# A change to a kernel

A Trainium2 kernel in raw Bass. Each change is traced through the code before it is run; then its result is given, and at the end why.

## The inputs

From the reference program:

~~~python
kernel_name = 'mk_adaln_ffn_d1_seqx_r4_c4f3bc'
~~~

The reference program's inputs, by name, type and shape:

~~~text
x: float32 [8, 256, 512]
cond_2048: float32 [8, 512]
L0_cond_W_ih: float32 [512, 1536]
L0_cond_W_hh: float32 [512, 1536]
L0_cond_b_ih: float32 [1536]
L0_cond_b_hh: float32 [1536]
L0_ffn_w_gate: float32 [512, 8]
L0_ffn_w_gate_up: float32 [8, 512, 512]
L0_ffn_w_down: float32 [8, 256, 512]
L0_ffn_w_sh_gate_up: float32 [512, 2048]
L0_ffn_w_sh_down: float32 [1024, 512]
~~~

## The kernel

This version passes the check below.

~~~python
from contextlib import ExitStack
import numpy as np
import concourse.bass as bass
from concourse import mybir
ALU = mybir.AluOpType
ACT = mybir.ActivationFunctionType
AX = mybir.AxisListType
F32 = mybir.dt.float32
F16 = mybir.dt.float16
U32 = mybir.dt.uint32
U8 = mybir.dt.uint8
P = 128
B, T, D = 8, 256, 512
KC = 4
E = 8
TB = 32
NBLK = T // TB
N = TB * B
SUB = 16
CH = 2048
NCHUNK = 24
A_SH = 2.0 ** -64
A_RT = 2.0 ** -74
CB = 1024.0
QUOTA = 3700.0
QUOTA_F = 3150.0
CATCH_UP = 3600.0
WINDOW_0 = 2500.0
WINDOW = 2000.0
WINDOW_A = 2600.0
EARLY = 9
LOAD_STEPS = 4
X_STEPS = 3
WINDOW_S = 2900.0
NEV = 4
BLOCKS = [(32 * k, 32) for k in range(8)]
class Flow:
    def __init__(self, nc, ctx):
        self.nc, self.ctx = nc, ctx
        self.q = {k: [] for k in ("pe", "dve", "act", "sp")}
        self.count = {}
        self.sems = {}
    def sem(self, name):
        self.sems[name] = self.ctx.enter_context(self.nc.semaphore(name))
        self.count[name] = 0
        return name
    def op(self, eng, fn, waits=(), post=None, by=1):
        if post is not None:
            self.count[post] += by
        self.q[eng].append((tuple(w for w in waits if w is not None), fn, post, by))
        return (post, self.count[post]) if post is not None else None
    def play(self, eng, e):
        met = {}
        for waits, fn, post, by in self.q[eng]:
            need = {}
            for s, v in waits:
                need[s] = max(need.get(s, 0), v)
            for s, v in need.items():
                if met.get(s, 0) < v:
                    e.wait_ge(self.sems[s], v)
                    met[s] = v
            ins = fn(e)
            if post is not None:
                ins.then_inc(self.sems[post], by)
def adaln_ffn(nc, x, h0, wih, whh, bih, bhh, wr, wgu, wd, ident, iota, y):
    with ExitStack() as ctx:
        f = Flow(nc, ctx)
        def psum(name):
            return ctx.enter_context(nc.psum_tensor(name, [P, 512], F32))
        arena = ctx.enter_context(nc.sbuf_tensor("arena", [P, 212800], U8))
        gi_d = nc.dram_tensor("gi_scratch", [NBLK, P, 12, N], F32)
        def view(off, n, dt):
            size = 2 if dt == F16 else 4
            return arena[:, off:off + n * size].bitcast(dt)
        psG = psum("psG")
        psM = psum("psM")
        psU = [psum("psU0"), psum("psU1")]
        psD = [psum(f"psD{i}") for i in range(4)]
        SHIFT = 2
        W_HH, W_GU, W_D = 0, 12, 60
        W_IH = 72
        X_MAX = W_GU + SHIFT + 16
        D_MAX = W_GU + SHIFT + 32
        U0 = 87 * CH
        def raw(slot, n):
            return view(slot * CH, n * 512, F32)
        def half(slot, part):
            return view(slot * CH + part * 1024, 512, F16)
        gi_2 = view(U0 + 8192, 3072, F32).rearrange("p (s f n) -> p s f n", s=2, f=12)
        hb = [view(U0 + 4096 * k, 2048, F16).rearrange("p (s c n) -> p s c n", s=2, c=KC) for k in range(2)]
        gi = [view(U0 + 8192 + 6144 * k, 1536, F32).rearrange("p (f n) -> p f n", f=12) for k in range(2)]
        xy = view(U0 + 20480, 1024, F32).rearrange("p (c n) -> p c n", c=KC)
        xp_raw = U0 + 20480
        XS = [U0 + 4096, U0 + 24576]
        ev = [view(o, 256, F32) for o in (71 * CH, 71 * CH + 1024, 86 * CH, 86 * CH + 1024)]
        X = [view(o, 256, F32) for o in (U0 + 24576, U0 + 25600, 86 * CH)]
        AH = [view(o, 512, F16).rearrange("p (s n) -> p s n", s=2) for o in (U0 + 26624, U0 + 27648, 86 * CH + 1024)]
        g0 = U0 + 28672
        Tt = view(g0, 576, F32).rearrange("p (f m) -> p f m", f=12)
        g0 += 2304
        Hs, zh, qq, zc, nc1 = [view(g0 + 128 * k, 32, F32) for k in range(5)]
        h0f = qq
        g0 += 640
        Uv = view(g0, 96, F32)
        g0 += 384
        c0 = g0
        idf = view(c0, 128, F32)
        idh = view(c0 + 512, 128, F16)
        sc = view(c0 + 768, 32, F32)
        iot = view(c0 + 896, 8, F32)
        bi = view(c0 + 928, 12, F32)
        bh = view(c0 + 976, 12, F32)
        bs = view(c0 + 1024, 12, F32)
        wr_h = view(c0 + 1072, 64, F16).rearrange("p (s n) -> p s n", s=2)
        hst = [view(c0 + 1200 + 256 * k, 128, F16).rearrange("p (c q n) -> p c q n", q=4, c=KC) for k in range(2)]
        mx = view(c0 + 1712, 48, F32)
        gcol = view(c0 + 1904, 16, F32)
        rt = view(c0 + 1968, 128, F32)
        wr_raw = rt[:, 0:32]
        cmb = view(c0 + 2480, 32, F16).rearrange("p (t s e) -> p t s e", t=2, s=2)
        idx = view(c0 + 2544, 16, U32)
        assert c0 + 2608 <= 212800
        for n_ in ("ld_i", "ld_a", "ld_x0", "ld_x1", "ld_ih0", "ld_ih1", "ld_hh0", "ld_hh1", "ld_e0", "ld_e1", "ld_l0", "ld_l1",
                   *(f"ld_gu{q}" for q in range(6)), *(f"ld_d{q}" for q in range(3)), "ld_gi0",
                   "ld_gi1", "ld_xy", "ld_xp", "st_y", "prep_v", "prep_a", "prep_p", "gi_p", "gi_a",
                   "gru_p", "gru_v", "gru_a", "ffn_p", "ffn_v", "ffn_a"):
            f.sem(n_)
        for k in range(NEV):
            f.sem(f"st_gi{k}")
        def ld(out, in_, post, *waits):
            return f.op("sp", lambda e: e.dma_start(out, in_), waits, post, 16)
        def pv(fn, *waits):
            return f.op("dve", fn, waits, "prep_v")
        def pa(fn, *waits):
            return f.op("act", fn, waits, "prep_a")
        def col(k):
            return sc[:, k:k + 1]
        (PX0, PIH, PHH, PR, PH, PX1, PX, PGU, PD) = range(9)
        SX0, SIH, SHH, SR, SH_, SX1, SX, SGU, SD = range(10, 19)
        (C_SH, C_TR, C_TN, C_GI0, C_GI1, C_GI, C_IR, C_MIR, C_TG, C_OUT, C_T0, C_T1) = range(20, 32)
        def piece(w, dst, first, n, sem, *waits):
            return ld(raw(dst, n), w[:, 512 * first:512 * (first + n)], sem, *waits)
        v_xp, v_xs, v_gi_piece, v_st = {}, {}, {}, {}
        now, at = [-X_STEPS], {}
        def load_xp(p):
            at[("x", p)] = now[0] + X_STEPS
            v_xp[p] = ld(view(xp_raw, 1024, F32), x[:, 1024 * p:1024 * (p + 1)], "ld_xp", v_xs.get(p - 1))
        v_i = ld(idf, ident, "ld_i")
        load_xp(0)
        v_ihl = [piece(wih, W_IH + SHIFT + 6 * q, 6 * q, 6, f"ld_ih{q}") for q in range(2)]
        v_hhl = [piece(whh, W_HH + SHIFT + 6 * q, 6 * q, 6, f"ld_hh{q}") for q in range(2)]
        for out, src in ((h0f, h0), (wr_raw, wr), (iot, iota), (bi, bih), (bh, bhh)):
            v_a = ld(out, src, "ld_a")
        def rowmax(out, in_, *waits):
            return pv(lambda e: e.tensor_reduce(out, in_, AX.X, ALU.max, apply_absolute_value=True), *waits)
        def rowsum(out, in_, *waits):
            return pa(lambda e: e.activation(in_, in_, ACT.Abs, accum_out=out), *waits)
        def spread(k0, nk, *dep):
            v = f.op("pe", lambda e: e.matmul(psM[0:nk, 0:128], gcol[:, k0:k0 + nk], idf[:, :], start=True, stop=True),
                     (*dep, v_i), "prep_p")
            v = pv(lambda e: e.tensor_reduce(mx[0:nk, 40:41], psM[0:nk, 0:128], AX.X, ALU.max), v)
            v = f.op("pe", lambda e: e.matmul(psM[:, 0:nk], mx[0:nk, 40:41].broadcast_to([nk, 128]), idf[0:nk, 0:nk],
                                              start=True, stop=True), (v,), "prep_p")
            return pv(lambda e: e.tensor_scalar(sc[:, k0:k0 + nk], psM[:, 0:nk], 2.0 ** -40, None, ALU.max), v)
        def floors(k0, nk, v):
            bits = sc[:, k0:k0 + nk].bitcast(U32)
            v = pv(lambda e: e.tensor_scalar(bits, bits, 0x7F800000, None, ALU.bitwise_and), v)
            v = pv(lambda e: e.reciprocal(sc[:, 10 + k0:10 + k0 + nk], sc[:, k0:k0 + nk]), v)
            return pv(lambda e: e.tensor_scalar(sc[:, 10 + k0:10 + k0 + nk], sc[:, 10 + k0:10 + k0 + nk],
                                                2.0 ** 14, None, ALU.mult), v)
        def prod(out, a, b, k, v):
            return pv(lambda e: e.scalar_tensor_tensor(out=col(out), in0=col(a), scalar=k, in1=col(b),
                                                       op0=ALU.mult, op1=ALU.mult), v)
        v_z = [pv(lambda e, k=k: e.memset(hst[k], 0.0)) for k in range(2)][-1]
        v_x0 = rowmax(gcol[:, PX0:PX0 + 1], view(xp_raw, 1024, F32), v_xp[0])
        rowmax(mx[:, 41:42], raw(W_IH + SHIFT, 6), v_ihl[0])
        v_ihm = pa(lambda e: e.activation(raw(W_D + 1, 3), raw(W_IH + SHIFT + 9, 3), ACT.Abs, accum_out=mx[:, 42:43]), v_ihl[1])
        v = rowmax(mx[:, 43:44], raw(W_IH + SHIFT + 6, 3), v_ihl[1])
        v = rowmax(gcol[:, PIH:PIH + 1], mx[:, 41:44], v, v_ihm)
        v = spread(PX0, 2, v)
        v_sc = floors(PX0, 2, v)
        def split(src, hi, lo, scale, *waits):
            v = pa(lambda e: e.activation(hi, src, ACT.Copy, scale=scale), *waits)
            return pv(lambda e: e.scalar_tensor_tensor(out=lo, in0=src, scalar=scale, in1=hi,
                                                       op0=ALU.mult, op1=ALU.subtract), v)
        def split_row(base, n, scale, dep, v):
            old = [v] * SHIFT
            for k in range(n):
                old.append(split(raw(base + SHIFT + k, 1), half(base + k, 0), half(base + k, 1), scale, dep(k), old[k]))
                yield old[-1]
        def x_raw(k):
            return view(xp_raw + CH * k, 512, F32)
        def x_half(p, k, part):
            return view(XS[p % 2] + CH * k + 1024 * part, 512, F16)
        for k in range(2):
            v_xs[0] = split(x_raw(k), x_half(0, k, 0), x_half(0, k, 1), col(SX0), v_xp[0], v_sc)
        load_xp(1)
        v_xl = [piece(x, X_MAX + 6 * q, 4 + 6 * q, 6, f"ld_x{q}") for q in range(2)]
        ih_split = split_row(W_IH, 12, col(SIH), lambda k: v_ihl[k // 6], v_sc)
        v_ihs = {k: next(ih_split) for k in range(8)}
        v_late = [piece(wd, D_MAX + 8 * q, EARLY + 8 * q, (8, 7)[q], f"ld_l{q}") for q in range(2)]
        v_gu = {q: piece(wgu, W_GU + SHIFT + 8 * q, 8 * q, 8, f"ld_gu{q}") for q in range(2)}
        v_t0 = prod(C_T0, PX0, PIH, 2.0 ** -28, v_sc)
        v_bias = {}
        c3 = lambda a: a.rearrange("p (c b) -> p c b", b=B)
        class Splits:
            def __init__(self, n, aps, scale, dep, start, done):
                self.n, self.aps, self.scale, self.dep, self.done = n, aps, scale, dep, done
                self.low = [start] * SHIFT
                self.high = []
            def ahead(self):
                k = len(self.high)
                if k < self.n and k < len(self.low) and self.dep(k) is not None:
                    src, hi, _ = self.aps(k)
                    self.high.append(pa(lambda e: e.activation(hi, src, ACT.Copy, scale=self.scale),
                                        *self.dep(k), self.low[k]))
                    return True
            def follow(self):
                k = len(self.low) - SHIFT
                src, hi, lo = self.aps(k)
                self.low.append(pv(lambda e: e.scalar_tensor_tensor(out=lo, in0=src, scalar=self.scale, in1=hi,
                                                                    op0=ALU.mult, op1=ALU.subtract), self.high[k]))
                self.done(k, self.low[-1])
            def ready(self):
                return len(self.low) - SHIFT < len(self.high)
            def over(self):
                return len(self.low) - SHIFT == self.n
        def in_place(base):
            return lambda k: (raw(base + SHIFT + k, 1), half(base + k, 0), half(base + k, 1))
        PROD = ((0, 0), (0, 1), (1, 0))
        act_now = []
        late_dve = []
        ew = []
        work = []
        act_work = []
        urgent = []
        gi_ps = [psU[0], psU[1], *psD]
        v_ev, v_evs, made = {}, {}, []
        def input_gates(p):
            while p not in v_xs:
                yield None
            for fc in range(12):
                n = 12 * p + fc
                ps = gi_ps[n % 6][:, 0:N]
                while n >= 6 and n - 6 not in v_ev:
                    yield None
                for c in range(KC):
                    for i, (px, pw) in enumerate(PROD):
                        w_ap = half(W_IH + fc // 4 * 4 + c, pw)[:, (fc % 4) * 128:(fc % 4) * 128 + 128]
                        x_ap = x_half(p, c // 2, px)[:, (c % 2) * 256:(c % 2) * 256 + 256]
                        st, sp_ = (c == 0 and i == 0), (c == KC - 1 and i == 2)
                        r = f.op("pe", lambda e, ps=ps, w_ap=w_ap, x_ap=x_ap, st=st, sp_=sp_:
                                 e.matmul(ps, w_ap, x_ap, start=st, stop=sp_),
                                 (v_ihs[fc // 4 * 4 + 3], v_xs[p], v_ev.get(n - 6)) if st else (), "gi_p" if sp_ else None)
                        yield 109.0
                def evacuate(n=n, fc=fc, ps=ps, r=r):
                    if p == 0:
                        o_ap, i_ap, free = gi_2[:, :, fc], ps.rearrange("p (s n) -> p s n", s=2), None
                    else:
                        o_ap, i_ap, free = ev[n % NEV], ps, v_evs.get(n - NEV)
                    cg = col((C_GI0, C_GI1, C_GI)[min(p, 2)])
                    if p == 0 and fc % 2:
                        v_ev[n] = pv(lambda e: e.tensor_scalar(o_ap, i_ap, cg, bs[:, fc:fc + 1], ALU.mult, ALU.add),
                                     r, v_bias[0])
                    else:
                        v_ev[n] = f.op("act", lambda e: e.activation(o_ap, i_ap, ACT.Identity, bias=bs[:, fc:fc + 1],
                                                                     scale=cg), (r, v_bias[min(p, 2)], free), "gi_a")
                    if p:
                        v_evs[n] = ld(gi_d[p, :, fc, :], ev[n % NEV], f"st_gi{n % NEV}", v_ev[n])
                        v_st.setdefault(p, []).append(v_evs[n])
                act_now.append(evacuate)
                made.append(n)
            v_gi_piece[p] = r
            if p + 2 < NBLK:
                split_x(p + 2)
            if p == NBLK - 1:
                while len(v_st.get(p, ())) < 12:
                    yield None
                stored = [w for q in v_st.values() for w in q]
                v_gi_read.extend((v_ev[12 * NBLK - 1], r, *stored[-4:]))
                while not v_gus:
                    yield None
                for q in range(3):
                    at[("d", q)] = now[0] + 2 + q
                    v_d[q] = piece(wd, W_D + SHIFT + EARLY + 5 * q, EARLY + 5 * q, 5, f"ld_d{q}", r, *v_gus, *stored)
                load_xy(0)
        v_d, v_gus, v_gs, v_ds = {}, [], {}, {}
        v_gil, v_xyl, v_xys = {}, {}, {}
        def load_gi(s, free):
            off = (s * SUB * B) % N
            p = (s * SUB * B) // N
            assert len(v_st[p]) == 12
            v_gil[s] = ld(gi[s % 2], gi_d[p, :, :, off:off + SUB * B], f"ld_gi{s % 2}", *v_st[p], free)
        def load_xy(b):
            v_xyl[b] = ld(xy[:, :, 0:BLOCKS[b][1] * B], of_tokens(x, b), "ld_xy", v_xys.get(b - 1, v_xs[NBLK - 1]))
        def of_tokens(a, b):
            t0, nt = BLOCKS[b]
            q, o = t0 // TB, (t0 % TB) * B
            return a[:, 1024 * q:1024 * (q + 1)].rearrange("p (c n) -> p c n", c=KC)[:, :, o:o + nt * B]
        splits = []
        junk = raw(W_GU, 2)
        bounds, v_xsums, v_sums, v_maxs, v_sx = [], [], [], [], []
        v_early = []
        def split_x(p):
            def done(k, v):
                if k == 1:
                    v_xs[p] = v
                    if p + 1 < NBLK:
                        load_xp(p + 1)
            def dep(k):
                if p in v_xp and (p == 1 or v_sx) and now[0] >= at[("x", p)]:
                    return (v_xp[p], v_s2) if p == 1 else (v_xp[p], v_sx[0], v_gi_piece[p - 2])
            splits.insert(0, Splits(2, lambda k: (x_raw(k), x_half(p, k, 0), x_half(p, k, 1)), col(SX1 if p == 1 else SX),
                                    dep, None, done))
        def sum_x(k):
            v_xsums.append(pa(lambda e: e.activation(raw(X_MAX + 2 * k, 2), raw(X_MAX + 2 * k, 2), ACT.Abs,
                                                     accum_out=gcol[:, 10 + k:11 + k]), v_xl[k // 3]))
            if k == 5:
                stages(PX, gcol[:, 10:16], then_x, 0)
        def then_x(v):
            v_sx.append(v)
            v = prod(C_T0, PX, PIH, 2.0 ** -28, v)
            v_bias[2] = prod(C_GI, C_T0, C_SH, 1.0, v)
        def bound(k, of, *waits):
            v_sums.append(pa(lambda e: e.activation(junk[:, 0:of.shape[-1]], of, ACT.Abs, accum_out=mx[:, k:k + 1]),
                             v_sums[-1] if v_sums else None, *waits))
            bounded(k)
        def bounded(k):
            bounds.append(k)
            if len(bounds) == 37:
                scales()
        def stages(k0, cols, then, at=None):
            got = {}
            def s1():
                v = rowmax(gcol[:, k0:k0 + 1], cols, *(q[-1] for q in (v_xsums, v_sums, v_maxs) if q))
                got["p"] = f.op("pe", lambda e: e.matmul(psM[0:1, 0:128], gcol[:, k0:k0 + 1], idf[:, :],
                                                         start=True, stop=True), (v, v_i), "prep_p")
            def s2():
                v = pv(lambda e: e.tensor_reduce(mx[0:1, 40:41], psM[0:1, 0:128], AX.X, ALU.max), got["p"])
                got["p"] = f.op("pe", lambda e: e.matmul(psM[:, 0:1], mx[0:1, 40:41].broadcast_to([1, 128]), idf[0:1, 0:1],
                                                         start=True, stop=True), (v,), "prep_p")
            def s3():
                v = pv(lambda e: e.tensor_scalar(sc[:, k0:k0 + 1], psM[:, 0:1], 2.0 ** -40, None, ALU.max), got["p"])
                then(floors(k0, 1, v))
            at = len(work) if at is None else at
            work[at:at] = [(300, s1), (300, s2), (1200, s3)]
        def scales():
            def done(k, v):
                if k % 4 == 3:
                    v_gs[k // 4] = v
                if k == 47:
                    v_gus.append(v)
            def then_gu(v):
                v = prod(C_TG, PGU, PH, 2.0 ** -29, v)
                splits.append(Splits(48, in_place(W_GU), col(SGU), lambda k: (v_gu[k // 8],), v, done))
            def then_d(v):
                v = prod(C_T0, PGU, PH, 2.0 ** 3, v)
                v = prod(C_T1, C_T0, C_T0, 1.0, v)
                v = prod(C_OUT, PD, C_T1, 2.0 ** -13, v)
                splits.append(Splits(24, in_place(W_D), col(SD), of_d, v, v_ds.__setitem__))
            def of_d(k):
                if v_gus and (k < EARLY or v_d and now[0] >= at[("d", (k - EARLY) // 5)]):
                    return v_gus[0], v_early[k // 5] if k < EARLY else v_d[(k - EARLY) // 5]
            stages(PGU, mx[:, 0:24], then_gu)
            stages(PD, mx[:, 24:37], then_d)
        gv = lambda fn, *w: f.op("dve", fn, w, "gru_v")
        ga = lambda fn, *w: f.op("act", fn, w, "gru_a")
        whv = [[view((W_HH + c * 3) * CH, 3 * 1024, F16)
                .rearrange("p (g s c k) -> p g s c k", g=3, s=2, c=KC)[:, :, part] for part in range(2)]
               for c in range(KC)]
        v_hb_free = {}
        block_of = [b for b, (t0, n) in enumerate(BLOCKS) for _ in range(n)]
        Tin = Tt.rearrange("p f (i m) -> p f m i", i=3)
        U3 = c3(Uv)
        Ur, Uz, Un = Uv[:, 0:32], Uv[:, 32:64], Uv[:, 64:96]
        def gt_of(t):
            return gi[t // SUB % 2][:, :, (t % SUB) * B:(t % SUB) * B + B]
        def place_gates(t, *waits):
            return ga(lambda e: e.activation(Tt[:, 0:8, 32:40], gt_of(t)[:, 0:8], ACT.Copy), v_gil[t // SUB], *waits)
        def step_pe(t):
            prev = hst[(t + 1) % 2]
            first = True
            for c in range(KC):
                for part in range(2):
                    for j in range(4):
                        w_ap = whv[c][part][:, :, :, 32 * j:32 * j + 32]
                        l_ap = prev[:, c].rearrange("p q n -> p (q n)")
                        o_ap = psG[32 * j:32 * j + 32, 0:384]
                        fin = c == KC - 1 and part == 1 and j == 3
                        r = f.op("pe", lambda e, o_ap=o_ap, l_ap=l_ap, w_ap=w_ap, c=c, part=part, j=j:
                                 e.matmul(o_ap, l_ap, w_ap, start=(c == 0 and part == 0), stop=(c == KC - 1 and part == 1),
                                          tile_position=(0, 32 * j)),
                                 (state["lo"], v_hhs[0]) if first else (), "gru_p" if fin else None)
                        first = False
            return r
        def step(t, v_mm):
            b = block_of[t]
            tl = t - BLOCKS[b][0]
            s = t // SUB
            gt = gt_of(t)
            new = hst[t % 2]
            t_r = gv(lambda e: e.transpose(Tt[:, 0:4, 0:32], psG[:, 0:128].rearrange("p (f m) -> p f m", m=32)), v_mm)
            t_zn = gv(lambda e: e.transpose(Tt[:, 4:12, 0:32], psG[:, 128:384].rearrange("p (f m) -> p f m", m=32)),
                      state["placed"])
            r_r = gv(lambda e: e.tensor_reduce(U3[:, 0:4], Tin[:, 0:4, 0:B], AX.X, ALU.add), t_r)
            s_r = ga(lambda e: e.activation(Ur, Ur, ACT.Tanh, scale=col(C_TR)), r_r)
            r_zn = gv(lambda e: e.tensor_reduce(U3[:, 4:12], Tin[:, 4:12, 0:B], AX.X, ALU.add), t_zn)
            s_z = ga(lambda e: e.activation(Uz, Uz, ACT.Tanh, scale=col(C_TR)), r_zn)
            q_ = gv(lambda e: e.scalar_tensor_tensor(out=qq, in0=Ur, scalar=1.0, in1=Un, op0=ALU.add, op1=ALU.mult),
                    s_r, r_zn)
            w_ = gv(lambda e: e.scalar_tensor_tensor(out=c3(qq), in0=c3(qq), scalar=0.5, in1=gt[:, 8:12, :],
                                                     op0=ALU.mult, op1=ALU.add), q_)
            s_n = ga(lambda e: e.activation(qq, qq, ACT.Tanh, scale=col(C_TN)), w_)
            zc_ = gv(lambda e: e.scalar_tensor_tensor(out=zc, in0=Uz, scalar=-1.0, in1=nc1, op0=ALU.add, op1=ALU.mult),
                     s_z)
            zh_ = gv(lambda e: e.scalar_tensor_tensor(out=zh, in0=Uz, scalar=1.0, in1=Hs, op0=ALU.add, op1=ALU.mult),
                     state["H"])
            m_ = gv(lambda e: e.tensor_tensor(zc, zc, qq, ALU.mult), s_n, zc_)
            if t + 1 < T:
                state["placed"] = place_gates(t + 1)
            while act_now:
                act_now.pop(0)()
            h_ = gv(lambda e: e.scalar_tensor_tensor(out=Hs, in0=zh, scalar=0.5, in1=zc, op0=ALU.mult, op1=ALU.add), m_)
            hi_ = gv(lambda e: e.scalar_tensor_tensor(out=new[:, :, 0], in0=c3(zh), scalar=0.5, in1=c3(zc),
                                                      op0=ALU.mult, op1=ALU.add))
            lo_ = gv(lambda e: e.tensor_tensor(new[:, :, 2], c3(Hs), new[:, :, 0], ALU.subtract), hi_)
            state["H"], state["lo"] = h_, lo_
            dst = hb[b % 2][:, :, :, tl * B:tl * B + B].rearrange("p s c n -> p c s n")
            src = new.rearrange("p c (s z) n -> p c s z n", s=2)[:, :, :, 0]
            free = v_gi_piece[NBLK - 2] if b == 1 else v_hb_free.get(b - 2)
            state["kept"] = ga(lambda e: e.activation(dst, src, ACT.Copy), lo_, free)
            if (t + 1) % SUB == 0 and s + 2 < T // SUB:
                load_gi(s + 2, w_)
        v_u_free = [None, None]
        v_x_free = [None] * 3
        v_ah_free = [None] * 3
        v_cb_free = [None]
        v_cmb_free = [None]
        v_d_free = [None] * 4
        turn = [0]
        current_nt = [N]
        gone = [0]
        finished = [-1]
        downs = [0]
        begun = set()
        def fv(fn, *w):
            return f.op("dve", fn, w, "ffn_v")
        def fa(fn, *w):
            return f.op("act", fn, w, "ffn_a")
        def ffn(b, v_h):
            t0, nt = BLOCKS[b][0], BLOCKS[b][1] * B
            ntc = nt // 128
            hh = hb[b % 2]
            current_nt[0] = nt
            def mm_(out, l_ap, r_ap, st, sp_, waits, post):
                return f.op("pe", lambda e: e.matmul(out, l_ap, r_ap, start=st, stop=sp_), waits,
                            "ffn_p" if post else None)
            route = {}
            lg = psM[:, 0:8 * ntc]
            m8, pr, p8, t1, t2 = (rt[:, 16 * k:16 * k + 8 * ntc] for k in range(5))
            fi, w2, sm = rt[:, 80:80 + 8 * ntc], rt[:, 96:96 + 8 * ntc], rt[:, 112:128]
            pair = lambda a: a.rearrange("p (t e) -> p t e", e=E)
            ix = idx[:, 0:8 * ntc]
            TC = (slice(0, 8), slice(8, 16))[:ntc]
            def router_1():
                for o in TC:
                    v = fv(lambda e, o=o: e.max(m8[:, o], lg[:, o]), route["l"])
                v = fv(lambda e: e.tensor_scalar(sm[:, 0:ntc], pair(m8)[:, :, 0], col(C_MIR), None, ALU.mult), v)
                for k, o in enumerate(TC):
                    a = fa(lambda e, k=k, o=o: e.activation(pr[:, o], lg[:, o], ACT.Exp, bias=sm[:, k:k + 1],
                                                            scale=col(C_IR), accum_out=sm[:, 2 + k:3 + k]), v)
                route["a"] = a
            def router_2():
                v = fv(lambda e: e.reciprocal(sm[:, 4:4 + ntc], sm[:, 2:2 + ntc]), route["a"])
                for k, o in enumerate(TC):
                    v = fv(lambda e, k=k, o=o: e.tensor_scalar(pr[:, o], pr[:, o], sm[:, 4 + k:5 + k], None, ALU.mult), v)
                for o in TC:
                    vm = fv(lambda e, o=o: e.max(p8[:, o], pr[:, o]), v)
                for o in TC:
                    vi = fv(lambda e, o=o: e.max_index(ix[:, o], p8[:, o], pr[:, o]), vm)
                route["s"] = fv(lambda e: e.tensor_tensor(sm[:, 6:6 + ntc], pair(p8)[:, :, 0], pair(p8)[:, :, 1], ALU.add), vm)
                route["i"] = fv(lambda e: e.tensor_copy(fi, ix), vi)
            def router_3():
                v = fv(lambda e: e.reciprocal(sm[:, 8:8 + ntc], sm[:, 6:6 + ntc]), route["s"])
                for k, o in enumerate(TC):
                    vt = fv(lambda e, k=k, o=o: e.tensor_scalar(t1[:, o], iot, fi[:, 8 * k:8 * k + 1], None, ALU.is_equal),
                            route["i"])
                for k, o in enumerate(TC):
                    vp = fv(lambda e, k=k, o=o: e.tensor_scalar(pr[:, o], pr[:, o], sm[:, 8 + k:9 + k], CB,
                                                                ALU.mult, ALU.mult), v)
                for k, o in enumerate(TC):
                    v = fv(lambda e, k=k, o=o: e.scalar_tensor_tensor(
                        out=t2[:, o], in0=iot, scalar=fi[:, 8 * k + 1:8 * k + 2], in1=t1[:, o],
                        op0=ALU.is_equal, op1=ALU.add), vt, vp)
                v = fv(lambda e: e.tensor_tensor(w2, pr, t2, ALU.mult), v)
                v = fv(lambda e: e.tensor_copy(cmb[:, 0:ntc, 0], pair(w2)), v, v_cmb_free[0])
                route["v"] = fv(lambda e: e.tensor_tensor(cmb[:, 0:ntc, 1], pair(w2), cmb[:, 0:ntc, 0], ALU.subtract), v)
            def logits():
                for tc in range(ntc):
                    for c in range(KC):
                        for i, (ph, pw) in enumerate(PROD):
                            st, sp_ = (c == 0 and i == 0), (c == KC - 1 and i == 2)
                            route["l"] = mm_(psM[:, tc * 8:tc * 8 + 8], hh[:, ph, c, tc * 128:tc * 128 + 128],
                                       wr_h[:, pw, c * 8:c * 8 + 8], st, sp_,
                                       (v_h, v_cb_free[0], v_small, ("prep_v", f.count["prep_v"])) if st else (), sp_)
                            yield 40.0
                for r_ in (router_1, router_2, router_3):
                    work.append((1000, r_))
            order = list(range(16, 24)) + list(range(16))
            done = {}
            def unit_cb(i):
                e_ = i // 2
                for tc in range(ntc):
                    for s in range(2):
                        l_ap = cmb[:, tc, s, e_:e_ + 1].broadcast_to([P, 128])
                        last = tc == ntc - 1 and s == 1
                        r = mm_(psM[:, 128 * tc:128 * tc + 128], l_ap, idh, s == 0, s == 1,
                                (route["v"], v_cb_free[0]), last)
                        if last:
                            route[e_] = r
                            v_cmb_free[0] = r
                        yield 60.0
            def unit_gu(n_, i):
                k = turn[0] % 2
                while turn[0] - 2 >= gone[0]:
                    yield None
                if i < 16:
                    cols = ((4 + i // 2, (i % 2) * 128), (4 + i // 2, 256 + (i % 2) * 128))
                else:
                    s = i - 16
                    cols = ((2 * (s // 4), (s % 4) * 128), (2 * (s // 4) + 1, (s % 4) * 128))
                for gu, (e_, o) in enumerate(cols):
                    while e_ not in v_gs:
                        yield None
                    for c in range(KC):
                        for j, (ph, pw) in enumerate(PROD):
                            st, sp_ = (c == 0 and j == 0), (c == KC - 1 and j == 2)
                            w_ap = half(W_GU + e_ * 4 + c, pw)[:, o:o + 128]
                            r = mm_(psU[k][:, 256 * gu:256 * gu + nt], w_ap, hh[:, ph, c, 0:nt], st, sp_,
                                    (v_h, v_u_free[k], v_gs[e_], *v_gi_read) if st else (), sp_ and gu == 1)
                            yield nt / 2.4 + 2.5
                return r
            def elementwise(n_, i, r):
                k, x_ = turn[0] % 2, turn[0] % 3
                turn[0] += 1
                t_, a_ = X[x_][:, 0:nt], AH[x_][:, :, 0:nt]
                g, u = psU[k][:, 0:nt], psU[k][:, 256:256 + nt]
                got = {}
                def gate():
                    got["a"] = fa(lambda e: e.activation(t_, g, ACT.Tanh, scale=col(C_TG)), r, v_x_free[x_], *v_gi_read)
                def up():
                    if "a" not in got:
                        gate()
                        act_now.remove(gate)
                    v = fv(lambda e: e.scalar_tensor_tensor(out=t_, in0=t_, scalar=1.0, in1=g,
                                                            op0=ALU.add, op1=ALU.mult), got["a"])
                    if late_dve:
                        late_dve.pop(0)()
                    al = A_RT if i < 16 else A_SH
                    v = fv(lambda e: e.scalar_tensor_tensor(out=t_, in0=t_, scalar=al, in1=u,
                                                            op0=ALU.mult, op1=ALU.mult), v)
                    v_u_free[k] = v
                    gone[0] += 1
                    if i < 16:
                        v = fv(lambda e: e.tensor_tensor(t_, t_, psM[:, 0:nt], ALU.mult), v, route[i // 2])
                        v_cb_free[0] = v
                    got["hi"] = fa(lambda e: e.activation(a_[:, 0], t_, ACT.Copy), v, v_ah_free[x_])
                    late_dve.append(low)
                def low():
                    v = fv(lambda e: e.tensor_tensor(a_[:, 1], t_, a_[:, 0], ALU.subtract), got["hi"])
                    v_x_free[x_] = v
                    done[n_] = (v, x_)
                act_now.append(gate)
                ew.append((1700 if nt == N else 1000, up))
            def unit_down(n_, i):
                while n_ not in done or (n_, i) and (i - 16) % 24 not in v_ds:
                    yield None
                v, k = done[n_]
                d_ = (i - 16) % 24
                for hc in range(4):
                    for j, (pa_, pw) in enumerate(PROD):
                        st, sp_ = (n_ == 0 and j == 0), (n_ == 23 and j == 2)
                        w_ap = half(W_D + d_, pw)[:, hc * 128:hc * 128 + 128]
                        r = mm_(psD[hc][:, 0:nt], w_ap, AH[k][:, pa_, 0:nt], st, sp_,
                                (v, v_ds[d_], v_d_free[hc]) if j == 0 else (), hc == 3 and j == 2)
                        yield nt / 2.4 + 2.5
                v_ah_free[k] = r
                downs[0] += 1
                if n_ == 23:
                    def finish(hc):
                        v = fv(lambda e: e.scalar_tensor_tensor(
                            out=xy[:, hc, 0:nt], in0=psD[hc][:, 0:nt], scalar=col(C_OUT), in1=xy[:, hc, 0:nt],
                            op0=ALU.mult, op1=ALU.add), r, v_xyl[b])
                        v_d_free[hc] = v
                        if hc == 3:
                            v_xys[b] = ld(of_tokens(y, b), xy[:, :, 0:nt], "st_y", v)
                            if b + 1 < len(BLOCKS):
                                load_xy(b + 1)
                            finished[0] = b
                    urgent.extend((350, lambda hc=hc: finish(hc)) for hc in range(4))
            started = turn[0]
            while b == 0 and not v_gi_read:
                yield None
            begun.add(b)
            for n_, i in enumerate(order):
                if n_ == 1:
                    while gone[0] < started:
                        yield None
                    yield from logits()
                r = yield from unit_gu(n_, i)
                if n_ == 23:
                    v_hb_free[b] = r
                while downs[0] < turn[0] - 2:
                    yield None
                if i >= 16:
                    elementwise(n_, i, r)
                if n_ > 1:
                    while finished[0] != b - 1:
                        yield None
                    yield from unit_down(n_ - 2, order[n_ - 2])
                if i < 16:
                    if i % 2 == 0:
                        while "v" not in route or (n_ - 1 not in done and not late_ok(n_ - 1)):
                            yield None
                        yield from unit_cb(i)
                    elementwise(n_, i, r)
            yield from unit_down(22, order[22])
            yield from unit_down(23, order[23])
        def late_ok(n_):
            return not ew
        def do_work(budget, a_budget=WINDOW_A):
            def spend(queue, n):
                left = budget
                while queue and left > 0 and n > 0:
                    c, fn = queue.pop(0)
                    fn()
                    left -= c
                    n -= 1
                    if fn.__name__ in ("s1", "s2"):
                        break
                return left
            budget = spend(urgent, 4)
            if not ew and late_dve:
                late_dve.pop(0)()
                budget -= 500
            budget = spend(ew, 1)
            for q in splits:
                while q.ready() and budget > 0:
                    q.follow()
                    q.ahead()
                    budget -= 700
                    a_budget -= 560
            splits[:] = [q for q in splits if not q.over()]
            budget = spend(work, 9)
            spend(ew, 1)
            for q in splits:
                while q.ahead():
                    a_budget -= 560
            while act_work and a_budget > 0:
                c, fn = act_work.pop(0)
                fn()
                a_budget -= c
        blocks = []
        def fill(budget):
            while budget > 0:
                for g in blocks[:2]:
                    c = next(g, "end")
                    if c == "end":
                        blocks.remove(g)
                        break
                    if c is not None:
                        budget -= c
                        break
                else:
                    return
        v_gi_read = []
        x_sums, v_hhs = [], []
        gates_0 = input_gates(0)
        def next_gates(k):
            for _ in gates_0:
                if len(made) > k:
                    break
        for k in range(4):
            next_gates(k)
        rowmax(gcol[:, PR:PR + 1], wr_raw, v_a)
        rowmax(gcol[:, PH:PH + 1], h0f, v_a)
        v = rowmax(mx[:, 44:45], raw(W_HH + SHIFT, 3), v_hhl[0])
        v_hm = pa(lambda e: e.activation(raw(W_D + 1, 9), raw(W_HH + SHIFT + 3, 9), ACT.Abs, accum_out=mx[:, 45:46]),
                  *v_hhl, v_ihm)
        v = rowmax(gcol[:, PHH:PHH + 1], mx[:, 44:46], v, v_hm)
        v = rowmax(gcol[:, PX1:PX1 + 1], view(xp_raw, 1024, F32), v_xp[1])
        v = spread(PHH, 4, v)
        v = pv(lambda e: e.tensor_scalar(col(PH), col(PH), 1.0, None, ALU.max), v)
        v_s2 = v = floors(PHH, 4, v)
        v_cs = prod(C_SH, SHH, SH_, 1.0, v)
        v_tn = prod(C_TN, PHH, PH, 2.0 ** -28, v)
        v = pv(lambda e: e.tensor_tensor(bs[:, 0:8], bi[:, 0:8], bh[:, 0:8], ALU.add), v_a)
        v = pv(lambda e: e.tensor_copy(bs[:, 8:12], bi[:, 8:12]), v_a)
        v = pv(lambda e: e.tensor_scalar(bs, bs, col(C_SH), None, ALU.mult), v_cs, v)
        v_bias[0] = prod(C_GI0, C_T0, C_SH, 1.0, v_cs)
        h03 = c3(h0f)
        v = pv(lambda e: e.tensor_scalar(hst[1][:, :, 0], h03, col(SH_), None, ALU.mult), v_s2, v_z)
        vh = pv(lambda e: e.tensor_scalar(Hs, h0f, col(SH_), None, ALU.mult), v_s2)
        vn = pv(lambda e: e.memset(nc1, -0.5))
        v_h0 = pv(lambda e: e.tensor_tensor(hst[1][:, :, 2], c3(Hs), hst[1][:, :, 0], ALU.subtract), v, vh)
        pv(lambda e: e.tensor_scalar(bh, bh, col(C_SH), None, ALU.mult), v_cs)
        pv(lambda e: e.tensor_scalar(nc1, nc1, col(SH_), None, ALU.mult), vn)
        v_tr = pv(lambda e: e.tensor_scalar(col(C_TR), col(C_TN), 0.5, None, ALU.mult), v_tn)
        v_bn = pv(lambda e: e.tensor_copy(Tt[:, 8:12, 32:40],
                                          bh[:, 8:12].rearrange("p (c o) -> p c o", o=1).broadcast_to([P, KC, B])), v_tr)
        state = {"lo": v_h0, "H": v_bn, "zh": None}
        for k in range(8, 12):
            v_ihs[k] = next(ih_split)
        hh_split = split_row(W_HH, 12, col(SHH), lambda k: v_hhl[k // 6], v_s2)
        for k in range(12):
            act_now.pop(0)()
            if k < 8:
                next_gates(k + 4)
            v_hh_k = next(hh_split)
        v_hhs.append(v_hh_k)
        for _ in gates_0:
            pass
        v = prod(C_T0, PX1, PIH, 2.0 ** -28, v_bias[0])
        v_bias[1] = prod(C_GI1, C_T0, C_SH, 1.0, v)
        split_x(1)
        prod(C_IR, PR, PH, 2.0 ** -28, v_s2)
        prod(C_MIR, PR, PH, -(2.0 ** -28), v_s2)
        v = pv(lambda e: e.tensor_scalar(wr_h[:, 0], wr_raw, col(SR), None, ALU.mult), v_s2)
        pv(lambda e: e.tensor_copy(idh, idf), v_i)
        v_small = pv(lambda e: e.scalar_tensor_tensor(out=wr_h[:, 1], in0=wr_raw, scalar=col(SR), in1=wr_h[:, 0],
                                                      op0=ALU.mult, op1=ALU.subtract), v)
        v_gil[0] = v_gil[1] = v_ev[10]
        state["placed"] = place_gates(0, v_ev[11])
        def bound_late(k):
            bound(24 + k, raw(D_MAX + 2 * k, 2 if k < 7 else 1), v_late[2 * k // 8])
        def bound_gu(k):
            bound(k, raw(W_GU + SHIFT + 2 * k, 2), v_gu[k // 4])
        def bound_early(k):
            bound(32 + k, raw(W_D + SHIFT + 2 * k, 2 if k < 4 else 1), v_early[2 * k // 5],
                  v_early[min(2 * k + 1, EARLY - 1) // 5])
        def max_gu(k):
            v_maxs.append(rowmax(mx[:, k:k + 1], raw(W_GU + SHIFT + 2 * k, 2), v_gu[k // 4]))
            bounded(k)
        def load_gu(q):
            v_gu[q] = piece(wgu, W_GU + SHIFT + 8 * q, 8 * q, 8, f"ld_gu{q}", (v_xsums if q < 4 else v_sums)[-1])
        def load_early(q):
            v_early.append(piece(wd, W_D + SHIFT + 5 * q, 5 * q, (5, 4)[q], f"ld_e{q}", v_hm))
        loads = [(load_gu, 2), (load_gu, 3), (load_early, 0), (load_early, 1)]
        due = []
        def late_bounded():
            loads[0:0] = [(load_gu, 4), (load_gu, 5)]
        def follow_load(fn, q, t):
            if fn is load_gu:
                due.append((t, work, [(1150, lambda k=k: max_gu(k)) for k in range(4 * q, 4 * q + 4)]))
            elif q:
                due.append((t, act_work, [(950, lambda k=k: bound_early(k)) for k in range(5)]))
        def next_load(t):
            if loads and len(v_xsums) == 6:
                fn, q = loads.pop(0)
                fn(q)
                follow_load(fn, q, t + LOAD_STEPS)
            while due and due[0][0] <= t:
                due[0][1].extend(due[0][2])
                due.pop(0)
        for k in range(6):
            act_work.append((950, lambda k=k: sum_x(k)))
        for k in range(8):
            act_work.append((950, lambda k=k: bound_late(k)))
        act_work.append((0, late_bounded))
        for q in range(2):
            follow_load(load_gu, q, 1 + q)
        do_work(0.0)
        blocks += [input_gates(p) for p in range(1, NBLK)]
        for t in range(T):
            b = block_of[t]
            now[0] = t
            while t == BLOCKS[b][0] and b >= 2 and b - 2 not in v_hb_free:
                fill(2700.0)
                while act_now:
                    act_now.pop(0)()
                do_work(2500.0)
            v_mm = step_pe(t)
            while t == BLOCKS[1][0] and NBLK - 2 not in v_gi_piece:
                fill(2700.0)
                while act_now:
                    act_now.pop(0)()
                do_work(2500.0)
            fill(QUOTA if t < TB else (CATCH_UP if b - 1 not in begun else QUOTA_F))
            step(t, v_mm)
            next_load(t)
            do_work(WINDOW_0 if t < TB else (WINDOW_S if splits else WINDOW))
            if t + 1 == BLOCKS[b][0] + BLOCKS[b][1]:
                blocks.append(ffn(b, state["kept"]))
        now[0] = 2 * T
        while blocks or urgent or work or ew or late_dve or splits:
            fill(2700.0)
            while act_now:
                act_now.pop(0)()
            do_work(2500.0)
        block = ctx.enter_context(nc.Block())
        @block.sync
        def _(e):
            f.play("sp", e)
            for s in ("st_y", *(f"st_gi{k}" for k in range(NEV))):
                e.wait_ge(f.sems[s], f.count[s])
        @block.tensor
        def _(e):
            f.play("pe", e)
        @block.vector
        def _(e):
            f.play("dve", e)
        @block.scalar
        def _(e):
            f.play("act", e)
def kernel(x, cond_2048, L0_cond_W_ih, L0_cond_W_hh, L0_cond_b_ih, L0_cond_b_hh, L0_ffn_w_gate,
           L0_ffn_w_gate_up, L0_ffn_w_down, L0_ffn_w_sh_gate_up, L0_ffn_w_sh_down):
    import concourse.bacc as _bacc
    from concourse.bass_utils import run_bass_kernel_spmd as _run
    c = np.ascontiguousarray
    def rows(w):
        k, m = w.shape
        return np.asarray(w).reshape(k // 128, 128, m).transpose(1, 0, 2)
    arrays = {
        "x": c(np.asarray(x).transpose(2, 1, 0).reshape(4, 128, 8, 256).transpose(1, 2, 0, 3).reshape(128, 8192)),
        "h0": c(rows(np.asarray(cond_2048).T).reshape(128, 32)),
        "wih": c(rows(L0_cond_W_ih).reshape(128, 4, 3, 512).transpose(0, 2, 1, 3).reshape(128, 6144)),
        "whh": c(rows(L0_cond_W_hh).reshape(128, 6144)),
        "bih": c(np.asarray(L0_cond_b_ih).reshape(12, 128).T),
        "bhh": c(np.asarray(L0_cond_b_hh).reshape(12, 128).T),
        "wr": c(rows(L0_ffn_w_gate).reshape(128, 32)),
        "wgu": c(np.concatenate([rows(L0_ffn_w_sh_gate_up).reshape(128, 4, 4, 512)[:, :, [0, 2, 1, 3]].transpose(0, 2, 1, 3),
                                 np.asarray(L0_ffn_w_gate_up).reshape(8, 4, 128, 512).transpose(2, 0, 1, 3)],
                                axis=1).reshape(128, 24576)),
        "wd": c(np.concatenate([rows(L0_ffn_w_sh_down), rows(np.asarray(L0_ffn_w_down).reshape(2048, 512))],
                               axis=1).reshape(128, 12288)),
        "ident": np.eye(128, dtype=np.float32),
        "iota": c(np.broadcast_to(np.arange(8, dtype=np.float32), (128, 8))),
    }
    nc = _bacc.Bacc("TRN2", target_bir_lowering=False, num_devices=1)
    args = [nc.dram_tensor(n, a.shape, mybir.dt.from_np(a.dtype), kind="ExternalInput").ap()
            for n, a in arrays.items()]
    out = nc.dram_tensor("y", (128, 8192), F32, kind="ExternalOutput").ap()
    adaln_ffn(nc, *args, out)
    r = _run(nc, [arrays], core_ids=[0])
    got = r.results[0]["y"]
    return c(got.reshape(128, 8, 4, 32, 8).transpose(4, 1, 3, 2, 0).reshape(8, 256, 512))
~~~

## The check

Each version is built for the chip and then run in the instruction-level simulator with its race detector on. The run must end, and the outputs must be finite and agree with the reference within bounds. A version can fail by a data race, a semaphore race, a deadlock, NaN or inf, wrong values, a read of memory that it has not written, or a refusal by the build. The simulator fills memory that was never written with NaN and refuses most reads of bytes that still belong to an earlier tile. The race detector takes semaphore waits and drains, with what follows from them, as order. Queue order serves between TensorE's matmuls and transposes, except in the row-tile case below; on another engine it does not order a compute instruction's write after an earlier compute instruction's read, whatever the distance. It also counts as data races, when nothing orders them, two engines on one PSUM bank and 32-partition quadrant, reads included; two matmuls from different row tiles of one tiling mode into one bank and quadrant; and two Pool instructions in which different Q7 cores both read or both write the same 16 partitions, the cores being counted from each operand's start partition. A wait on an engine's compute instruction covers its earlier compute instructions. Most reads of SBUF or PSUM bytes last written under another tensor's name are refused, padding included.

## Change 1, to the kernel above

~~~diff
--- before.py
+++ after.py
@@ -23,7 +23,7 @@
 A_RT = 2.0 ** -74
 CB = 1024.0
 QUOTA = 3700.0
-QUOTA_F = 3150.0
+QUOTA_F = 3050.0
 CATCH_UP = 3600.0
 WINDOW_0 = 2500.0
 WINDOW = 2000.0
@@ -301,6 +301,7 @@
         junk = raw(W_GU, 2)
         bounds, v_xsums, v_sums, v_maxs, v_sx = [], [], [], [], []
         v_early = []
+        scaled = []
         def split_x(p):
             def done(k, v):
                 if k == 1:
@@ -354,6 +355,7 @@
                 v = prod(C_TG, PGU, PH, 2.0 ** -29, v)
                 splits.append(Splits(48, in_place(W_GU), col(SGU), lambda k: (v_gu[k // 8],), v, done))
             def then_d(v):
+                scaled.append(v)
                 v = prod(C_T0, PGU, PH, 2.0 ** 3, v)
                 v = prod(C_T1, C_T0, C_T0, 1.0, v)
                 v = prod(C_OUT, PD, C_T1, 2.0 ** -13, v)
@@ -604,7 +606,7 @@
             begun.add(b)
             for n_, i in enumerate(order):
                 if n_ == 1:
-                    while gone[0] < started:
+                    while gone[0] < started or not scaled:
                         yield None
                     yield from logits()
                 r = yield from unit_gu(n_, i)
~~~

### Trace

1. Hunks in order.
   - `QUOTA_F = 3050.0`: the nominal nanoseconds of filler TensorE work per recurrence step drop by 100. No buffer is named.
   - `scaled = []`: a Python list in the builder.
   - `scaled.append(v)` at the top of `then_d`: set once the stage for `PD` has been emitted.
   - `while gone[0] < started or not scaled`: holds `logits()`, which writes bank `psM`, until then.
   - No tile, semaphore, operand or instruction is added. Only emission order can move.

2. Is `scaled` visible where it is used? It is created before `scales` and `ffn` run, and both are nested in the same function. The closures only append to it or test it, so there is no rebinding error.

3. Can the new wait stop the builder?
   - `then_d` is called by `s3` of `stages(PD, ...)`, queued in `work` when `len(bounds) == 37`. The count is 24 (`max_gu`), 8 (`bound_late`) and 5 (`bound_early`).
   - Loads are issued by `next_load(t)`: gu2 and gu3 near t=1 and 2, then the early pieces and gu4/gu5 by about t=6, with `LOAD_STEPS = 4`. The bounds end near t=12.
   - Gate and up splits follow at about four per step (`budget -= 700` out of 2500), so 48 end in the high twenties. While they run they take the budget ahead of `spend(work, 9)`, so the later `PD` stages can be emitted about when ffn 0 starts.
   - Once those splits end, `work` advances. None of `s1`, `s2`, `s3` needs anything from ffn 0 after unit 0. Unit 0's `up` goes through `ew`, which is spent separately. The wait opens.

4. Could a loop with frozen `now[0]` hang? At t=64, `while t == BLOCKS[b][0] and b >= 2 and b - 2 not in v_hb_free` calls `fill` and `do_work`. Down splits need `now[0] >= at[("d", q)]`, with `at = now[0] + 2 + q` set when gates 7 finish, near t=31. That leaves thresholds near 35, below 64. The loop progresses.

5. What does the gate do to `psM`? Stages write `psM[0:1, 0:128]` and `psM[:, 0:1]`; logits write `psM[:, 0:16]`. Interleaved, a stage's `start=True` would overwrite or clear bits beneath logits: the Trainium skill's PSUM page says a first matmul clears bits for the whole bank in the written quadrants. With the gate, logits are emitted after the final `s3`, and their first matmul waits on `("prep_v", f.count["prep_v"])`, which covers VectorE's read of `psM[:, 0:1]`. TensorE's own writes land in issue order. This removes a hazard.

6. Later blocks: `scaled` is never emptied, so blocks 1 to 7 see the old condition. Their logits still wait for `v_cb_free[0]`.

7. Does the smaller quota let two ffn generators overlap?
   - One unit costs 24 × 109.17 + 12 × 109.17 = 3930; 24 units cost 94320. Logits add 960 and `unit_cb` adds 8 × 4 × 60 = 1920, total 97200.
   - 32 × 3050 = 97600. `fill` overshoots by part of a matmul per step, and a block's first step has `CATCH_UP`, so roughly 98500 is available. It still fits, with less slack than at 3150.

8. What if block b lags? `blocks[:2]` tries the second generator only when the first yields None. The dangerous place is a unit with i < 16 whose `unit_gu` has filled `psU[k]` while `turn` has not moved: the next block's unit 0 would take the same `k`.
   - In the tail, `unit_down(n_ - 2)` needs `low` of two units earlier. Between lie 3930 + 2620 = 6550 of work, above 2 × 3159, so two `do_work` calls normally intervene: one for `up`, the next for `low`.
   - `unit_cb` on even i needs `not ew`; 3930 of work lies between, more than one fill.
   - A None there is unlikely at 3050, more so than at a larger quota. Under `CATCH_UP`, 2 × 3709 exceeds 6550, so a lagging tail could stall. That remains a small risk, since block 0's start may lose a step to the gate.

9. Other resources at a shifted schedule: `hb` reuse is held by `v_hb_free` and the t-start loop, `psU` by `v_u_free`, `psD` by `v_d_free`, `X` and `AH` by `v_x_free` and `v_ah_free`, `xy` by `v_xys` and `v_xyl`. Each wait is recorded at emission and follows the moved order.

10. Forecast: a pass. The riskiest access is the next block's first write of `psU[k]` if the slower pace leaves a lagging tail. The arithmetic of steps 7 and 8 makes that unlikely, though it does not exclude it. The `psM` reuse is closed by `or not scaled` together with the `prep_v` wait in `logits`.

Verdict before the run: it passes the check (chance of passing: 77 in 100).

### Result

The version passed the check.

## Why change 1 passed

A near version failed with a data race:

~~~text
PsumBankConflict: PSUM bank conflict (core 0): DVE READ(psM) and the earlier PE WRITE(psM) both use PSUM bank 1, partitions 0-31, and nothing orders them: the earlier instruction is PE instruction #2265 and engine DVE is only synchronized with PE instructions through #2241.
Prior Instruction I-2748 :  PE Matmult out=[dt.float32@psM_set+8:[[512, 128], [1, 8]]] in=[dt.float16@arena_set+105648:[[106400, 128], [1, 8]], dt.float16@arena_set+91008:[[106400, 128], [1, 128]]] start_tensor_calc=False stop_tensor_calc=True tile_size=(128, 128) tile_position=(0, 0)  update:S[ffn_p]++1
[cut]
~~~

From that version to this one:

~~~diff
--- before.py
+++ after.py
@@ -24,5 +24,5 @@
 CB = 1024.0
 QUOTA = 3700.0
-QUOTA_F = 3020.0
+QUOTA_F = 3050.0
 CATCH_UP = 3600.0
 WINDOW_0 = 2500.0
@@ -30,5 +30,5 @@
 WINDOW_A = 2600.0
 EARLY = 9
-LOAD_STEPS = 5
+LOAD_STEPS = 4
 X_STEPS = 3
 WINDOW_S = 2900.0
@@ -302,4 +302,5 @@
         bounds, v_xsums, v_sums, v_maxs, v_sx = [], [], [], [], []
         v_early = []
+        scaled = []
         def split_x(p):
             def done(k, v):
@@ -355,4 +356,5 @@
                 splits.append(Splits(48, in_place(W_GU), col(SGU), lambda k: (v_gu[k // 8],), v, done))
             def then_d(v):
+                scaled.append(v)
                 v = prod(C_T0, PGU, PH, 2.0 ** 3, v)
                 v = prod(C_T1, C_T0, C_T0, 1.0, v)
@@ -605,5 +607,5 @@
             for n_, i in enumerate(order):
                 if n_ == 1:
-                    while gone[0] < started:
+                    while gone[0] < started or not scaled:
                         yield None
                     yield from logits()
~~~

Among the producers that `psM` serves are the scale stages, emitted in pieces over several `do_work` calls, and the router `logits`. VectorE's stage reads wait only on the stage matmul, for example `psM[:, 0:1], 2.0 ** -40, None, ALU.max), got["p"]`. If `logits()` is emitted between that matmul and the read, that wait does not order the read after the logits writes.

The near run shows this. Its prior instruction writes eight columns at `psM_set+8` and posts `ffn_p`: the last logits matmul of the second token chunk. Two chunks of 12 make 24, exactly 2265 − 2241, so the whole logits group lies past what DVE had waited for. The message does not name the reader. The router's and `up`'s reads of `psM` wait on that matmul or a later one, so it is a stage read, in `s2` or `s3` of the `PD` stages.

Here `scaled.append(v)` runs inside the final `s3`, after its reads are emitted, and `or not scaled` holds `logits()` until then. The first logits matmul then waits on `("prep_v", f.count["prep_v"])`, which covers those reads. The rule comes from the check and the message, and the PSUM page agrees: two engines on one bank and quadrant need an order.

The base kernel has no gate; its emission timing likely put the reads first. `QUOTA_F` and `LOAD_STEPS` also differ, and their separate effect is not run.

On a chip. No chip run of this version is shown, and a pass in the simulator leaves that open.

The trace in hindsight. The forecast was right. Step 5 decided it: the gate puts logits after the final `s3`, and the `prep_v` wait orders them after VectorE's read. It described the hazard as a stage matmul damaging logits; the near run shows the other direction, a VectorE read with logits already written behind its wait. Step 3 correctly found that the up splits can delay the `PD` stages to about the start of ffn 0.

The counts in step 7 recompute: 3930 per unit, 960 for logits, 1920 for `unit_cb`, 97200 in all.

Step 8 left the `psU` overlap open and step 10 ranked it first; the pass settles it for this simulated schedule only. Step 9 rested on the recorded waits without quoting each line.

To carry over. When a pacing change moves emission order, check each PSUM bank and quadrant shared by two emitters: a consumer that waits only on its own producer, and whose engine has no other covering wait, drain or barrier, is safe only if the other emitter's writes from another engine to that bank and quadrant cannot be emitted between them, as the gate on `scaled` ensures here.
